# Four-layer graph network with gated messages, batch statistics and row normalisation

A Trainium2 kernel in raw Bass, and a series of changes to it. Each change is traced through the code, then its result is given.

Node features stay on chip in `feat`, a [128, 50000] buffer with channels on the partitions, while `table`, `resid` and the aggregates live in DRAM. Each step is a `phase` with its own semaphores and one instruction stream per engine, closed by `nc.clear_and_free_semaphores(sems)` and `nc.all_engine_barrier()`. `over_blocks` peels blocks 0 and 1, loops over 31 further pairs of 768-column blocks, then runs block 64 and an 80-column tail; `s` picks one of two slots, and credits of 2 posted at the start of a phase let a producer run two blocks ahead. `scatter_messages` works on tiles of 128 edges: a matmul with the equality matrix `same` adds the messages of equal destinations, duplicates are sent to spare rows from N upward, and an accumulating indirect DMA adds the totals to `agg`. The matmul phases pass blocks between the tensor, scalar and vector engines, counting blocks on one semaphore per hand-over.

## The inputs

The reference program's inputs, by name, type and shape:

~~~text
x: float32 [50000, 128]
src: int32 [50000]
dst: int32 [50000]
edge_attr_128: float32 [50000, 128]
edge_attr_64: float32 [50000, 64]
L0_gnn_W_f: float32 [128, 320]
L0_gnn_b_f: float32 [128]
L0_gnn_W_s: float32 [128, 320]
L0_gnn_b_s: float32 [128]
L0_gnn_gamma: float32 [128]
L0_gnn_beta: float32 [128]
L1_gnn_W1: float32 [3, 128, 128]
L1_gnn_b1: float32 [3, 128]
L1_gnn_g_mlp: float32 [3, 128]
L1_gnn_be_mlp: float32 [3, 128]
L1_gnn_W2: float32 [3, 128, 128]
L1_gnn_b2: float32 [3, 128]
L1_gnn_g_out: float32 [3, 128]
L1_gnn_be_out: float32 [3, 128]
~~~

## The kernel

This version passes the check below.

~~~python
import concourse.bass as bass
from concourse import mybir
from contextlib import ExitStack, contextmanager
F32 = mybir.dt.float32
I32 = mybir.dt.int32
ALU = mybir.AluOpType
ACT = mybir.ActivationFunctionType
P = 128
N = 50000
E = 50000
C = 128
D0 = 64
LAYERS = 3
EPS = 1e-5
T = 6
BLOCK = T * P
HALF = BLOCK // 2
BLOCKS = N // BLOCK
PAIRS = BLOCKS // 2
TILES = N // P
TAIL = N - TILES * P
CHUNKS = 2 * BLOCKS + 1
BANK = 512
AGG = C + 4
AGG_ROWS = N + P
assert N == E and N == BLOCKS * BLOCK + TAIL and BLOCKS % 2 == 1 and TILES == BLOCKS * T
def sbuf(nc, name, shape, dt):
    return nc.sbuf_tensor(f"{name}_{nc.next_id()}", shape, dt)
def psum(nc, name, shape, dt):
    return nc.psum_tensor(f"{name}_{nc.next_id()}", shape, dt)
@contextmanager
def phase(nc, names):
    sems = [nc.alloc_semaphore(f"{n}_{nc.next_id()}") for n in names.split()]
    with nc.Block() as block:
        yield (block, *sems)
    nc.clear_and_free_semaphores(sems)
    nc.all_engine_barrier()
class Chain:
    def __init__(self, eng, sem, at, per):
        self.eng, self.sem, self.base, self.per, self.n = eng, sem, at * per, per, 0
    def mark(self, instruction):
        instruction.then_inc(self.sem, 1)
        self.n += 1
    def wait(self):
        self.eng.wait_ge(self.sem, self.base + self.n)
    def then(self, instruction):
        self.mark(instruction)
        self.wait()
    def end(self):
        assert self.n == self.per, (self.n, self.per)
def alone(eng):
    eng.nop(nofuse=True)
def over_blocks(eng, body):
    body(0, 0, 0, T, BLOCK)
    body(1, 1, 0, T, BLOCK)
    with eng.Fori(1, PAIRS) as pair:
        body(2 * pair, 0, pair, T, BLOCK)
        body(2 * pair + 1, 1, pair, T, BLOCK)
    body(BLOCKS - 1, 0, PAIRS, T, BLOCK)
    body(BLOCKS, 1, PAIRS, 1, TAIL)
def over_tiles(eng, body):
    with eng.Fori(0, TILES) as tile:
        body(tile, P)
    body(TILES, TAIL)
def first(b):
    return isinstance(b, int) and b < 2
def halves(columns):
    return [(0, 0, HALF), (1, HALF, HALF)] if columns == BLOCK else [(0, 0, columns)]
def feat_block(feat, b, columns):
    v = feat[:, bass.ds(b * BLOCK, columns)]
    return v.rearrange("p (a c) -> p a c", a=2) if columns == BLOCK else v
def banks(ps, columns):
    return ps[:, :, 0:HALF] if columns == BLOCK else ps[:, 0, 0:columns]
def tile_in_banks(ps, j, rows, width):
    return ps[0:rows, j // 3, (j % 3) * P:(j % 3) * P + width]
def node_block(dram, b, columns):
    rows = dram[bass.ds(b * BLOCK, columns), :]
    return rows.rearrange("(t p) c -> p t c", p=P) if columns == BLOCK else rows
def node_slot(buf, s, columns):
    return buf[:, s, :, :] if columns == BLOCK else buf[0:columns, s, 0, :]
def gnn_kernel(nc, x, src, dst, edge128, edge64, w_src, w_dst, w_edge, vectors, w1, w2, out):
    ctx = ExitStack()
    with ctx:
        keep = lambda name, shape, dt=F32: ctx.enter_context(sbuf(nc, name, shape, dt))
        feat = keep("feat", [P, N])
        ident = keep("ident", [P, P])
        lower = keep("lower", [P, P])
        src_ix = keep("src_ix", [P, TILES + 1], I32)
        dst_ix = keep("dst_ix", [P, TILES + 1], I32)
        dst_f = keep("dst_f", [P, TILES + 1])
        vecs = keep("vecs", [P, vectors.shape[1]])
        scale = keep("scale", [P, 2])
        table = nc.dram_tensor("table", [N, C], F32).ap()
        resid = nc.dram_tensor("resid", [N, C], F32).ap()
        agg0 = nc.dram_tensor("agg0", [AGG_ROWS, AGG], F32).ap()
        agg1 = nc.dram_tensor("agg1", [AGG_ROWS, C], F32).ap()
        GAMMA0, BETA0 = 0, 1
        B1, GM, BM, B2, GO, BO = (lambda l, k=k: 2 + 6 * l + k for k in range(6))
        load_constants(nc, src, dst, vectors, ident, lower, src_ix, dst_ix, dst_f, vecs)
        load_nodes(nc, x, feat, ident)
        scatter_messages(nc, x, edge64, (w_src, w_dst, w_edge), ident, lower, src_ix, dst_ix, dst_f, agg0)
        add_sums(nc, agg0, feat, ident, mean=True)
        norm_stats(nc, feat, vecs, scale, GAMMA0, BETA0)
        layer_norm(nc, feat, scale, ident, x, table, resid)
        for l in range(LAYERS):
            last = l == LAYERS - 1
            scatter_messages(nc, table, edge128, None, ident, lower, src_ix, dst_ix, dst_f, agg1)
            add_sums(nc, agg1, feat, ident, mean=False)
            first_product(nc, w1[l], feat, vecs, scale, B1(l), GM(l), BM(l))
            second_product(nc, w2[l], feat, vecs, scale, B2(l), GO(l), BO(l))
            if not last:
                write_table(nc, feat, scale, ident, table)
        layer_norm(nc, feat, scale, ident, resid, out, None)
def load_constants(nc, src, dst, vectors, ident, lower, src_ix, dst_ix, dst_f, vecs):
    groups = [(g, min(P, TILES - g)) for g in range(0, TILES, P)]
    with ExitStack() as ctx:
        raw = ctx.enter_context(sbuf(nc, "raw", [P, 2, len(groups) + 1, P], I32))
        rawf = ctx.enter_context(sbuf(nc, "rawf", [P, 2, len(groups) + 1, P], F32))
        ps = ctx.enter_context(psum(nc, "ps_ix", [P, 2, BANK], F32))
        with phase(nc, "zeroed ones_done loaded rawf_done turned copied dst_done") as \
                (block, zeroed, ones_done, loaded, rawf_done, turned, copied, dst_done):
            @block.sync
            def _(sp):
                sp.wait_ge(zeroed, 1)
                n = 0
                for k, a in enumerate((src, dst)):
                    for g, (first, tiles) in enumerate(groups):
                        sp.dma_start(raw[0:tiles, k, g, :],
                                     a[first * P:(first + tiles) * P].rearrange("(t p) -> t p", p=P)).then_inc(loaded, 16)
                    sp.dma_start(raw[0:1, k, len(groups), 0:TAIL],
                                 a[TILES * P:N].rearrange("(a p) -> a p", a=1)).then_inc(loaded, 16)
                    n += len(groups) + 1
                sp.dma_start(vecs[:, :], vectors).then_inc(loaded, 16)
                sp.wait_ge(loaded, 16 * (n + 1))
            @block.gpsimd
            def _(pool):
                pool.memset(ident[:, :], 0.0).then_inc(ones_done, 1)
                pool.memset(lower[:, :], 1.0).then_inc(ones_done, 1)
                pool.wait_ge(ones_done, 2)
                pool.affine_select(out=ident[:, :], in_=ident[:, :], compare_op=ALU.not_equal, fill=1.0,
                                   base=0, pattern=[[-1, P]], channel_multiplier=1).then_inc(ones_done, 1)
                pool.affine_select(out=lower[:, :], in_=lower[:, :], compare_op=ALU.is_gt, fill=0.0,
                                   base=0, pattern=[[-1, P]], channel_multiplier=1).then_inc(ones_done, 1)
            @block.vector
            def _(dve):
                dve.memset(raw[:, :, :, :], 0).then_inc(zeroed, 1)
                dve.wait_ge(loaded, 16 * (2 * (len(groups) + 1) + 1))
                dve.tensor_copy(rawf[:, :, :, :], raw[:, :, :, :]).then_inc(rawf_done, 1)
                dve.wait_ge(turned, 1)
                dve.tensor_copy(src_ix[:, :], ps[:, 0, 0:TILES + 1]).then_inc(copied, 1)
                dve.tensor_copy(dst_ix[:, :], ps[:, 1, 0:TILES + 1]).then_inc(copied, 1)
                dve.tensor_copy(dst_f[:, :], ps[:, 1, 0:TILES + 1]).then_inc(copied, 1)
            @block.tensor
            def _(pe):
                pe.wait_ge(rawf_done, 1)
                pe.wait_ge(ones_done, 4)
                for k in range(2):
                    for g, (first, tiles) in enumerate(groups + [(TILES, 1)]):
                        last = pe.transpose(ps[:, k, first:first + tiles], rawf[0:tiles, k, g, :], ident[0:tiles, 0:tiles])
                last.then_inc(turned, 1)
def load_nodes(nc, x, feat, ident):
    with ExitStack() as ctx:
        rows = ctx.enter_context(sbuf(nc, "rows", [P, 2, T, C], F32))
        ps = [ctx.enter_context(psum(nc, f"ps_turn{s}", [P, 2, BANK], F32)) for s in range(2)]
        with phase(nc, "rows0 rows1 rows_free turned turned_free") as (block, rows0, rows1, rows_free, turned, turned_free):
            rows_loaded = (rows0, rows1)
            @block.sync
            def _(sp):
                def load(b, s, use, tiles, columns):
                    sp.wait_ge(rows_free, b + 1)
                    alone(sp)
                    sp.dma_start(node_slot(rows, s, columns), node_block(x, b, columns)).then_inc(rows_loaded[s], 16)
                over_blocks(sp, load)
            @block.tensor
            def _(pe):
                pe.sem_inc(rows_free, 2)
                def turn(b, s, use, tiles, columns):
                    pe.wait_ge(turned_free, b + 1)
                    pe.wait_ge(rows_loaded[s], use * 16 + 16)
                    n = P if columns == BLOCK else columns
                    for j in range(tiles):
                        last = pe.transpose(tile_in_banks(ps[s], j, P, n), rows[0:n, s, j, :], ident[0:n, 0:n])
                    last.then_inc(turned, 1)
                    pe.wait_ge(turned, b + 1)
                    pe.sem_inc(rows_free, 1)
                over_blocks(pe, turn)
            @block.scalar
            def _(act):
                act.sem_inc(turned_free, 2)
                def store(b, s, use, tiles, columns):
                    act.wait_ge(turned, b + 1)
                    alone(act)
                    act.activation(feat_block(feat, b, columns), banks(ps[s], columns), ACT.Copy).then_inc(turned_free, 1)
                over_blocks(act, store)
def zero_rows(nc, agg):
    rows, width = agg.shape
    words = rows * width // 16
    piece = 1
    for k in range(1, 3001):
        if words % k == 0:
            piece = k
    flat = agg.rearrange("r w -> (r w)").rearrange("(a n) -> a n", a=16)
    with ExitStack() as ctx:
        zeros = ctx.enter_context(sbuf(nc, "zeros", [16, piece], F32))
        with phase(nc, "zeros_set zeroed") as (block, zeros_set, zeroed):
            @block.vector
            def _(dve):
                dve.memset(zeros[:, :], 0.0).then_inc(zeros_set, 1)
            @block.sync
            def _(sp):
                sp.wait_ge(zeros_set, 1)
                with sp.Fori(0, words // piece) as k:
                    sp.dma_start(flat[:, bass.ds(k * piece, piece)], zeros[:, :]).then_inc(zeroed, 16)
                sp.wait_ge(zeroed, words // piece * 16)
def scatter_messages(nc, table, edges, gates, ident, lower, src_ix, dst_ix, dst_f, agg):
    zero_rows(nc, agg)
    width = agg.shape[1]
    d = edges.shape[1]
    spare = [N + 0, 1]
    with ExitStack() as ctx:
        sb = lambda name, shape, dt=F32: ctx.enter_context(sbuf(nc, name, shape, dt))
        six, dix, gix = (sb(n, [P, 1], I32) for n in ("six", "dix", "gix"))
        ds_, place, low, to, tof = (sb(n, [P, 1]) for n in ("dst_here", "place", "low", "to", "tof"))
        same, tmp = sb("same", [P, P]), sb("tmp", [P, P])
        xs, ed, msg, total = sb("xs", [P, C]), sb("ed", [P, d]), sb("msg", [P, width]), sb("total", [P, width])
        if gates:
            xd, tT = sb("xd", [P, C]), sb("tT", [P, 3, P])
            weights = sb("gate_w", [P, 3, 2 * C])
            e1, e2 = sb("e1", [P, C]), sb("e2", [P, C])
        ps_d = ctx.enter_context(psum(nc, "ps_dst", [P, BANK], F32))
        ps_m = ctx.enter_context(psum(nc, "ps_total", [P, BANK], F32))
        ps_t = ctx.enter_context(psum(nc, "ps_turned", [P, 3, P], F32))
        ps_z = ctx.enter_context(psum(nc, "ps_z", [P, 2 * C], F32))
        names = "ready wloaded indexed dst_turned edge_loaded gathered added index_made msg_made summed total_made turned turned_copied gated gate_vals vec"
        with phase(nc, names) as (block, ready, wloaded, indexed, dst_turned, edge_loaded, gathered, added, index_made,
                                  msg_made, summed, total_made, turned, turned_copied, gated, gate_vals, vec):
            @block.sync
            def _(sp):
                if gates:
                    sp.dma_start(weights[:, 0, :], gates[0]).then_inc(wloaded, 16)
                    sp.dma_start(weights[:, 1, :], gates[1]).then_inc(wloaded, 16)
                    sp.dma_start(weights[0:D0 + 1, 2, :], gates[2]).then_inc(wloaded, 16)
                def load(t, rows):
                    sp.wait_ge(indexed, t + 1)
                    alone(sp)
                    sp.dma_start(ed[0:rows, :], edges[bass.ds(t * P, rows), :]).then_inc(edge_loaded, 16)
                over_tiles(sp, load)
            @block.gpsimd
            def _(pool):
                pool.iota(gix[:, :], [[0, 1]], base=N, channel_multiplier=1).then_inc(ready, 1)
                def tile(t, rows):
                    pool.wait_ge(indexed, t + 1)
                    alone(pool)
                    pool.indirect_dma_start(xs[0:rows, :], None, table,
                                            bass.IndirectOffsetOnAxis(ap=six[0:rows, 0:1], axis=0)).then_inc(gathered, 16)
                    if gates:
                        pool.indirect_dma_start(xd[0:rows, :], None, table,
                                                bass.IndirectOffsetOnAxis(ap=dix[0:rows, 0:1], axis=0)).then_inc(gathered, 16)
                    pool.wait_ge(total_made, t + 1)
                    alone(pool)
                    pool.indirect_dma_start(agg, bass.IndirectOffsetOnAxis(ap=dix[0:rows, 0:1], axis=0),
                                            total[0:rows, :], None, compute_op=ALU.add).then_inc(added, 16)
                over_tiles(pool, tile)
            @block.tensor
            def _(pe):
                if gates:
                    pe.wait_ge(wloaded, 48)
                def tile(t, rows):
                    pe.wait_ge(indexed, t + 1)
                    pe.transpose(ps_d[0:rows, 0:rows], ds_[0:rows, 0:1].to_broadcast([rows, rows]),
                                 ident[0:rows, 0:rows]).then_inc(dst_turned, 1)
                    if gates:
                        pe.wait_ge(gathered, 32 * t + 32)
                        pe.wait_ge(edge_loaded, 16 * t + 16)
                        pe.transpose(ps_t[:, 0, 0:rows], xs[0:rows, :], ident[0:rows, 0:rows])
                        pe.transpose(ps_t[:, 1, 0:rows], xd[0:rows, :], ident[0:rows, 0:rows])
                        pe.transpose(ps_t[0:D0, 2, 0:rows], ed[0:rows, :], ident[0:rows, 0:rows]).then_inc(turned, 1)
                        pe.wait_ge(turned_copied, t + 1)
                        pe.matmul(ps_z[0:rows, :], tT[:, 0, 0:rows], weights[:, 0, :], start=True, stop=False)
                        pe.matmul(ps_z[0:rows, :], tT[:, 1, 0:rows], weights[:, 1, :], start=False, stop=False)
                        pe.matmul(ps_z[0:rows, :], tT[0:D0 + 1, 2, 0:rows], weights[0:D0 + 1, 2, :],
                                  start=False, stop=True).then_inc(gated, 1)
                    pe.wait_ge(msg_made, t + 1)
                    pe.matmul(ps_m[0:rows, 0:width], same[0:rows, 0:rows], msg[0:rows, :],
                              start=True, stop=True).then_inc(summed, 1)
                over_tiles(pe, tile)
            if gates:
                @block.scalar
                def _(act):
                    def tile(t, rows):
                        act.wait_ge(turned, t + 1)
                        act.activation(tT[:, 0:2, 0:rows], ps_t[:, 0:2, 0:rows], ACT.Copy)
                        act.activation(tT[0:D0, 2, 0:rows], ps_t[0:D0, 2, 0:rows], ACT.Copy).then_inc(turned_copied, 1)
                        act.wait_ge(gated, t + 1)
                        act.activation(e1[0:rows, :], ps_z[0:rows, 0:C], ACT.Exp, scale=-1.0)
                        act.activation(e2[0:rows, :], ps_z[0:rows, C:2 * C], ACT.Abs).then_inc(gate_vals, 1)
                        act.wait_ge(gate_vals, 3 * t + 1)
                        act.activation(e2[0:rows, :], e2[0:rows, :], ACT.Exp, scale=-1.0).then_inc(gate_vals, 1)
                        act.wait_ge(gate_vals, 3 * t + 2)
                        act.activation(e2[0:rows, :], e2[0:rows, :], ACT.Ln, bias=1.0).then_inc(gate_vals, 1)
                    over_tiles(act, tile)
            @block.vector
            def _(dve):
                dve.wait_ge(ready, 1)
                dve.tensor_copy(place[:, :], gix[:, :]).then_inc(ready, 1)
                dve.wait_ge(ready, 2)
                if gates:
                    dve.memset(tT[D0:D0 + 1, 2, :], 1.0)
                    dve.memset(msg[:, C:AGG], 1.0).then_inc(ready, 1)
                    dve.wait_ge(ready, 3)
                def tile(t, rows):
                    ch = Chain(dve, vec, t, 7 if gates else 6)
                    r = slice(0, rows)
                    dve.tensor_copy(six[r, :], src_ix[r, bass.ds(t, 1)])
                    dve.tensor_copy(dix[r, :], dst_ix[r, bass.ds(t, 1)])
                    dve.tensor_copy(ds_[r, :], dst_f[r, bass.ds(t, 1)]).then_inc(indexed, 1)
                    dve.wait_ge(dst_turned, t + 1)
                    dve.wait_ge(indexed, t + 1)
                    ch.then(dve.tensor_scalar(same[r, r], ps_d[r, r], ds_[r, 0:1], None, ALU.is_equal))
                    ch.then(dve.tensor_tensor_reduce(out=tmp[r, r], in0=same[r, r], in1=lower[r, r], scale=1.0, scalar=0.0,
                                                     op0=ALU.mult, op1=ALU.add, accum_out=low[r, :]))
                    ch.then(dve.tensor_tensor(to[r, :], place[r, :], ds_[r, :], ALU.subtract))
                    ch.then(dve.scalar_tensor_tensor(out=tof[r, :], in0=low[r, :], scalar=0.0, in1=to[r, :],
                                                     op0=ALU.is_gt, op1=ALU.mult))
                    if gates:
                        dve.wait_ge(gate_vals, 3 * t + 3)
                        ch.then(dve.scalar_tensor_tensor(out=e2[r, :], in0=ps_z[r, C:2 * C], scalar=0.0, in1=e2[r, :],
                                                         op0=ALU.max, op1=ALU.add))
                        ch.then(dve.tensor_scalar(e1[r, :], e1[r, :], 1.0, None, ALU.add))
                        ch.then(dve.reciprocal(e1[r, :], e1[r, :]))
                        dve.tensor_tensor(msg[r, 0:C], e2[r, :], e1[r, :], ALU.mult).then_inc(msg_made, 1)
                    else:
                        dve.wait_ge(gathered, 16 * t + 16)
                        dve.wait_ge(edge_loaded, 16 * t + 16)
                        ch.then(dve.tensor_tensor(tmp[r, 0:C], xs[r, :], ed[r, :], ALU.add))
                        ch.mark(dve.tensor_scalar(msg[r, :], tmp[r, 0:C], 0.0, None, ALU.max))
                        ch.wait()
                        dve.sem_inc(msg_made, 1)
                    dve.wait_ge(summed, t + 1)
                    dve.tensor_copy(total[r, :], ps_m[r, 0:width])
                    dve.tensor_tensor(dix[r, :], tof[r, :], ds_[r, :], ALU.add).then_inc(total_made, 1)
                    dve.wait_ge(added, 16 * t + 16)
                    ch.end()
                over_tiles(dve, tile)
def add_sums(nc, agg, feat, ident, mean):
    width = agg.shape[1]
    with ExitStack() as ctx:
        sb = lambda name, shape, dt=F32: ctx.enter_context(sbuf(nc, name, shape, dt))
        rows_ = sb("sum_rows", [P, width])
        cnt, rec = sb("cnt", [P, 1]), sb("rec", [P, 1])
        ps = ctx.enter_context(psum(nc, "ps_sums", [P, P], F32))
        with phase(nc, "loaded scaled turned added vec") as (block, loaded, scaled, turned, added, vec):
            @block.sync
            def _(sp):
                sp.sem_inc(added, 1)
                def load(t, rows):
                    sp.wait_ge(added, t + 1)
                    alone(sp)
                    sp.dma_start(rows_[0:rows, :], agg[bass.ds(t * P, rows), :]).then_inc(loaded, 16)
                over_tiles(sp, load)
            @block.tensor
            def _(pe):
                def tile(t, rows):
                    pe.wait_ge(scaled, t + 1)
                    pe.transpose(ps[:, 0:rows], rows_[0:rows, 0:C], ident[0:rows, 0:rows]).then_inc(turned, 1)
                over_tiles(pe, tile)
            @block.vector
            def _(dve):
                def tile(t, rows):
                    r = slice(0, rows)
                    dve.wait_ge(loaded, 16 * t + 16)
                    if mean:
                        ch = Chain(dve, vec, t, 3)
                        ch.then(dve.tensor_scalar(cnt[r, :], rows_[r, C:C + 1], 1.0, None, ALU.max))
                        ch.then(dve.reciprocal(rec[r, :], cnt[r, :]))
                        ch.then(dve.tensor_scalar(rows_[r, 0:C], rows_[r, 0:C], rec[r, 0:1], None, ALU.mult))
                        ch.end()
                    dve.sem_inc(scaled, 1)
                    dve.wait_ge(turned, t + 1)
                    here = feat[:, bass.ds(t * P, rows)]
                    dve.tensor_tensor(here, here, ps[:, 0:rows], ALU.add).then_inc(added, 1)
                over_tiles(dve, tile)
def batch_scale(dve, act_sem, var_sem, chain, stats, mv, scale, vecs, gamma, beta, bias=None):
    chain.then(dve.bn_aggr(mv[:, 0:2], stats[:, :, :].rearrange("p a b -> p (a b)")))
    dve.tensor_scalar(mv[:, 1:2], mv[:, 1:2], EPS, None, ALU.add).then_inc(var_sem, 1)
    dve.wait_ge(act_sem, 1)
    chain.then(dve.reciprocal(mv[:, 3:4], mv[:, 2:3]))
    chain.then(dve.tensor_tensor(scale[:, 0:1], mv[:, 3:4], vecs[:, gamma:gamma + 1], ALU.mult))
    if bias is not None:
        chain.then(dve.tensor_tensor(mv[:, 0:1], mv[:, 0:1], vecs[:, bias:bias + 1], ALU.add))
    chain.then(dve.tensor_tensor(mv[:, 3:4], mv[:, 0:1], scale[:, 0:1], ALU.mult))
    dve.tensor_tensor(scale[:, 1:2], vecs[:, beta:beta + 1], mv[:, 3:4], ALU.subtract)
def root_of(act, act_sem, var_sem, mv):
    act.wait_ge(var_sem, 1)
    act.activation(mv[:, 2:3], mv[:, 1:2], ACT.Sqrt).then_inc(act_sem, 1)
def norm_stats(nc, feat, vecs, scale, gamma, beta):
    with ExitStack() as ctx:
        stats = ctx.enter_context(sbuf(nc, "stats", [P, CHUNKS, 6], F32))
        mv = ctx.enter_context(sbuf(nc, "mv", [P, 4], F32))
        with phase(nc, "taken root var vec") as (block, taken, root, var, vec):
            @block.vector
            def _(dve):
                def take(b, s, use, tiles, columns):
                    for c, at, w in halves(columns):
                        dve.bn_stats(stats[:, bass.ds(2 * b + c, 1), :].rearrange("p a b -> p (a b)"),
                                     feat[:, bass.ds(b * BLOCK + at, w)]).then_inc(taken, 1)
                over_blocks(dve, take)
                dve.wait_ge(taken, CHUNKS)
                batch_scale(dve, root, var, Chain(dve, vec, 0, 4), stats, mv, scale, vecs, gamma, beta)
            @block.scalar
            def _(act):
                root_of(act, root, var, mv)
def first_product(nc, w, feat, vecs, scale, bias, gamma, beta):
    with ExitStack() as ctx:
        stats = ctx.enter_context(sbuf(nc, "stats", [P, CHUNKS, 6], F32))
        mv = ctx.enter_context(sbuf(nc, "mv", [P, 4], F32))
        w_sb = ctx.enter_context(sbuf(nc, "w_sb", [P, C], F32))
        ps = [ctx.enter_context(psum(nc, f"ps_h{s}", [P, 2, BANK], F32)) for s in range(2)]
        with phase(nc, "w_loaded product taken stored root var vec") as (block, w_loaded, product, taken, stored, root, var, vec):
            @block.sync
            def _(sp):
                sp.dma_start(w_sb[:, :], w).then_inc(w_loaded, 16)
            @block.tensor
            def _(pe):
                pe.wait_ge(w_loaded, 16)
                def multiply(b, s, use, tiles, columns):
                    pe.wait_ge(stored, b + 1)
                    for c, at, n in halves(columns):
                        last = pe.matmul(ps[s][:, c, 0:n], w_sb[:, :], feat[:, bass.ds(b * BLOCK + at, n)], start=True, stop=True)
                    last.then_inc(product, 1)
                over_blocks(pe, multiply)
            @block.scalar
            def _(act):
                act.sem_inc(stored, 2)
                def store(b, s, use, tiles, columns):
                    act.wait_ge(product, b + 1)
                    alone(act)
                    act.activation(feat_block(feat, b, columns), banks(ps[s], columns), ACT.Identity,
                                   bias=vecs[:, bias:bias + 1]).then_inc(stored, 1)
                over_blocks(act, store)
                root_of(act, root, var, mv)
            @block.vector
            def _(dve):
                def take(b, s, use, tiles, columns):
                    dve.wait_ge(stored, b + 3)
                    alone(dve)
                    for c, at, n in halves(columns):
                        last = dve.bn_stats(stats[:, bass.ds(2 * b + c, 1), :].rearrange("p a b -> p (a b)"),
                                            feat[:, bass.ds(b * BLOCK + at, n)])
                    last.then_inc(taken, 1)
                over_blocks(dve, take)
                dve.wait_ge(taken, BLOCKS + 1)
                batch_scale(dve, root, var, Chain(dve, vec, 0, 4), stats, mv, scale, vecs, gamma, beta)
def second_product(nc, w, feat, vecs, scale, bias, gamma, beta):
    with ExitStack() as ctx:
        stats = ctx.enter_context(sbuf(nc, "stats", [P, CHUNKS, 6], F32))
        mv = ctx.enter_context(sbuf(nc, "mv", [P, 4], F32))
        w_sb = ctx.enter_context(sbuf(nc, "w_sb", [P, C], F32))
        hidden = ctx.enter_context(sbuf(nc, "hidden", [P, 2, BLOCK], F32))
        ps = [ctx.enter_context(psum(nc, f"ps_h{s}", [P, 2, BANK], F32)) for s in range(2)]
        with phase(nc, "w_loaded made product used root var vec") as (block, w_loaded, made, product, used, root, var, vec):
            @block.sync
            def _(sp):
                sp.dma_start(w_sb[:, :], w).then_inc(w_loaded, 16)
            @block.scalar
            def _(act):
                def make(b, s, use, tiles, columns):
                    act.wait_ge(product, b + 1)
                    alone(act)
                    act.activation(hidden[:, s, 0:columns], feat[:, bass.ds(b * BLOCK, columns)], ACT.Relu,
                                   bias=scale[:, 1:2], scale=scale[:, 0:1]).then_inc(made, 1)
                over_blocks(act, make)
                root_of(act, root, var, mv)
            @block.tensor
            def _(pe):
                pe.wait_ge(w_loaded, 16)
                pe.sem_inc(product, 2)
                def multiply(b, s, use, tiles, columns):
                    pe.wait_ge(used, b + 1)
                    pe.wait_ge(made, b + 1)
                    for c, at, n in halves(columns):
                        last = pe.matmul(ps[s][:, c, 0:n], w_sb[:, :], hidden[:, s, at:at + n], start=True, stop=True)
                    last.then_inc(product, 1)
                over_blocks(pe, multiply)
            @block.vector
            def _(dve):
                dve.sem_inc(used, 2)
                def take(b, s, use, tiles, columns):
                    dve.wait_ge(product, b + 3)
                    alone(dve)
                    for c, at, n in halves(columns):
                        dve.bn_stats(stats[:, bass.ds(2 * b + c, 1), :].rearrange("p a b -> p (a b)"), ps[s][:, c, 0:n])
                    dve.tensor_scalar(feat_block(feat, b, columns), banks(ps[s], columns), vecs[:, bias:bias + 1], None,
                                      ALU.add).then_inc(used, 1)
                over_blocks(dve, take)
                dve.wait_ge(used, 2 + BLOCKS + 1)
                batch_scale(dve, root, var, Chain(dve, vec, 0, 5), stats, mv, scale, vecs, gamma, beta, bias)
def write_table(nc, feat, scale, ident, table):
    with ExitStack() as ctx:
        new = ctx.enter_context(sbuf(nc, "new", [P, 2, BLOCK], F32))
        rows = ctx.enter_context(sbuf(nc, "rows", [P, 2, T, C], F32))
        ps = [ctx.enter_context(psum(nc, f"ps_turn{s}", [P, 2, BANK], F32)) for s in range(2)]
        with phase(nc, "made kept turned rows_made written0 written1") as \
                (block, made, kept, turned, rows_made, written0, written1):
            written = (written0, written1)
            @block.scalar
            def _(act):
                def make(b, s, use, tiles, columns):
                    act.wait_ge(turned, b + 1)
                    act.wait_ge(kept, b + 1)
                    alone(act)
                    act.activation(new[:, s, 0:columns], feat[:, bass.ds(b * BLOCK, columns)], ACT.Relu,
                                   bias=scale[:, 1:2], scale=scale[:, 0:1]).then_inc(made, 1)
                over_blocks(act, make)
            @block.gpsimd
            def _(pool):
                pool.sem_inc(kept, 2)
                def copy(b, s, use, tiles, columns):
                    pool.wait_ge(made, b + 1)
                    alone(pool)
                    pool.tensor_copy(feat[:, bass.ds(b * BLOCK, columns)], new[:, s, 0:columns]).then_inc(kept, 1)
                over_blocks(pool, copy)
            @block.tensor
            def _(pe):
                pe.sem_inc(turned, 2)
                def turn(b, s, use, tiles, columns):
                    pe.wait_ge(rows_made, b + 1)
                    pe.wait_ge(made, b + 1)
                    n = P if columns == BLOCK else columns
                    for j in range(tiles):
                        last = pe.transpose(tile_in_banks(ps[s], j, n, P), new[:, s, j * P:j * P + n], ident[:, :])
                    last.then_inc(turned, 1)
                over_blocks(pe, turn)
            @block.vector
            def _(dve):
                dve.sem_inc(rows_made, 2)
                def store(b, s, use, tiles, columns):
                    dve.wait_ge(turned, b + 3)
                    if not first(b):
                        dve.wait_ge(written[s], use * 16)
                    rows_of(dve.tensor_copy, rows, s, ps[s], columns).then_inc(rows_made, 1)
                over_blocks(dve, store)
            @block.sync
            def _(sp):
                def write(b, s, use, tiles, columns):
                    sp.wait_ge(rows_made, b + 3)
                    alone(sp)
                    sp.dma_start(node_block(table, b, columns), node_slot(rows, s, columns)).then_inc(written[s], 16)
                over_blocks(sp, write)
                for s in range(2):
                    sp.wait_ge(written[s], 16 * (PAIRS + 1))
def rows_of(copy, rows, s, ps, columns):
    if columns == BLOCK:
        return copy(rows[:, s, :, :].rearrange("p (a j) c -> p a (j c)", a=2), ps[:, :, 0:HALF])
    return copy(rows[0:columns, s, 0, :], ps[0:columns, 0, 0:C])
def layer_norm(nc, feat, scale, ident, skip, out, also):
    with ExitStack() as ctx:
        sb = lambda name, shape, dt=F32: ctx.enter_context(sbuf(nc, name, shape, dt))
        normed = sb("normed", [P, 2, BLOCK])
        rows = sb("rows", [P, 2, T, C])
        stats = sb("row_stats", [P, T, 6])
        mv = sb("row_mv", [P, T, 2])
        root, rec = sb("row_root", [P, T]), sb("row_rec", [P, T])
        ps = [ctx.enter_context(psum(nc, f"ps_turn{s}", [P, 2, BANK], F32)) for s in range(2)]
        back = [ctx.enter_context(psum(nc, f"ps_back{s}", [P, 2, BANK], F32)) for s in range(2)]
        stores = 2 if also is not None else 1
        with phase(nc, "made turned loaded0 loaded1 summed var_made root_made rows_made turned_back feat_stored written0 written1 vec") as \
                (block, made, turned, loaded0, loaded1, summed, var_made, root_made, rows_made, turned_back,
                 feat_stored, written0, written1, vec):
            loaded, written = (loaded0, loaded1), (written0, written1)
            @block.sync
            def _(sp):
                def load(b, s, use, tiles, columns):
                    if not first(b):
                        sp.wait_ge(written[s], use * 16 * stores)
                        alone(sp)
                    if also is not None:
                        sp.wait_ge(turned_back, b + 1)
                        alone(sp)
                    sp.dma_start(node_slot(rows, s, columns), node_block(skip, b, columns)).then_inc(loaded[s], 16)
                over_blocks(sp, load)
            @block.scalar
            def _(act):
                act.sem_inc(feat_stored, 2)
                def make(b, s, use, tiles, columns):
                    act.wait_ge(turned, b + 1)
                    alone(act)
                    act.activation(normed[:, s, 0:columns], feat[:, bass.ds(b * BLOCK, columns)], ACT.Identity,
                                   bias=scale[:, 1:2], scale=scale[:, 0:1]).then_inc(made, 1)
                    act.wait_ge(var_made, b + 1)
                    act.activation(root[:, 0:tiles], mv[:, 0:tiles, 1], ACT.Sqrt).then_inc(root_made, 1)
                    if also is not None:
                        act.wait_ge(turned_back, b + 3)
                        alone(act)
                        act.activation(feat_block(feat, b, columns), banks(back[s], columns), ACT.Copy).then_inc(feat_stored, 1)
                over_blocks(act, make)
            @block.tensor
            def _(pe):
                pe.sem_inc(turned, 2)
                pe.sem_inc(turned_back, 2)
                def turn(b, s, use, tiles, columns):
                    pe.wait_ge(summed, b + 1)
                    pe.wait_ge(made, b + 1)
                    n = P if columns == BLOCK else columns
                    for j in range(tiles):
                        last = pe.transpose(tile_in_banks(ps[s], j, n, P), normed[:, s, j * P:j * P + n], ident[:, :])
                    last.then_inc(turned, 1)
                    if also is not None:
                        pe.wait_ge(feat_stored, b + 1)
                        pe.wait_ge(rows_made, b + 1)
                        for j in range(tiles):
                            last = pe.transpose(tile_in_banks(back[s], j, P, n), rows[0:n, s, j, :], ident[0:n, 0:n])
                        last.then_inc(turned_back, 1)
                over_blocks(pe, turn)
            @block.vector
            def _(dve):
                dve.sem_inc(summed, 2)
                def norm(b, s, use, tiles, columns):
                    n = P if columns == BLOCK else columns
                    ch = Chain(dve, vec, b, 4)
                    dve.wait_ge(loaded[s], use * 16 + 16)
                    dve.wait_ge(turned, b + 3)
                    add = lambda o, i: dve.tensor_tensor(o, o, i, ALU.add)
                    rows_of(add, rows, s, ps[s], columns).then_inc(summed, 1)
                    dve.wait_ge(summed, b + 3)
                    for j in range(tiles):
                        last = dve.bn_stats(stats[0:n, j, :], rows[0:n, s, j, :])
                    ch.then(last)
                    alone(dve)
                    for j in range(tiles):
                        last = dve.bn_aggr(mv[0:n, j, :], stats[0:n, j, :])
                    ch.then(last)
                    dve.tensor_scalar(mv[0:n, 0:tiles, 1], mv[0:n, 0:tiles, 1], EPS, None, ALU.add).then_inc(var_made, 1)
                    dve.wait_ge(root_made, b + 1)
                    ch.then(dve.reciprocal(rec[0:n, 0:tiles], root[0:n, 0:tiles]))
                    for j in range(tiles):
                        last = dve.tensor_scalar(rows[0:n, s, j, :], rows[0:n, s, j, :], mv[0:n, j, 0:1], rec[0:n, j:j + 1],
                                                 ALU.subtract, ALU.mult)
                    ch.then(last)
                    dve.sem_inc(rows_made, 1)
                    ch.end()
                over_blocks(dve, norm)
            @block.gpsimd
            def _(pool):
                def write(b, s, use, tiles, columns):
                    pool.wait_ge(rows_made, b + 1)
                    alone(pool)
                    pool.dma_start(node_block(out, b, columns), node_slot(rows, s, columns)).then_inc(written[s], 16)
                    if also is not None:
                        pool.dma_start(node_block(also, b, columns), node_slot(rows, s, columns)).then_inc(written[s], 16)
                over_blocks(pool, write)
                for s in range(2):
                    pool.wait_ge(written[s], 16 * stores * (PAIRS + 1))
def kernel(**inputs):
    import numpy as _np
    import concourse.bacc as _bacc
    from concourse import mybir as _mybir
    from concourse.bass_utils import run_bass_kernel_spmd as _run
    get = lambda name: _np.asarray(inputs[name])
    both = _np.concatenate([get("L0_gnn_W_f"), get("L0_gnn_W_s")], axis=0).T
    biases = _np.concatenate([get("L0_gnn_b_f"), get("L0_gnn_b_s")])[None, :]
    vectors = [get("L0_gnn_gamma"), get("L0_gnn_beta")]
    for l in range(LAYERS):
        vectors += [get(f"L1_gnn_{n}")[l] for n in ("b1", "g_mlp", "be_mlp", "b2", "g_out", "be_out")]
    arrays = {
        "x": get("x"), "src": get("src"), "dst": get("dst"),
        "edge128": get("edge_attr_128"), "edge64": get("edge_attr_64"),
        "w_src": both[C:2 * C], "w_dst": both[0:C], "w_edge": _np.concatenate([both[2 * C:], biases], axis=0),
        "vectors": _np.stack(vectors, axis=1), "w1": get("L1_gnn_W1"), "w2": get("L1_gnn_W2"),
    }
    arrays = {f"in_{k}": _np.ascontiguousarray(v) for k, v in arrays.items()}
    nc = _bacc.Bacc("TRN2", target_bir_lowering=False, num_devices=1, dynamic_dma_scratch_size=8192)
    args = [nc.dram_tensor(k, v.shape, _mybir.dt.from_np(v.dtype), kind="ExternalInput").ap() for k, v in arrays.items()]
    out = nc.dram_tensor("out", [N, C], F32, kind="ExternalOutput").ap()
    gnn_kernel(nc, *args, out)
    r = _run(nc, [arrays], core_ids=[0])
    return r.results[0]["out"]
~~~

## The check

Each version is built for the chip and then run in the instruction-level simulator with its race detector on. The run must end, and the outputs must be finite and agree with the reference within bounds. A version can fail by a data race (a PSUM bank conflict among them), a semaphore race, a deadlock, NaN or inf, wrong values, a read of memory that it has not written, or a refusal by the build. The simulator fills memory that was never written with NaN and refuses most reads of bytes that still belong to an earlier tile.

## Change 1, to the kernel above

~~~diff
--- before.py
+++ after.py
@@ -62,8 +62,6 @@
     with eng.Fori(0, TILES) as tile:
         body(tile, P)
     body(TILES, TAIL)
-def first(b):
-    return isinstance(b, int) and b < 2
 def halves(columns):
     return [(0, 0, HALF), (1, HALF, HALF)] if columns == BLOCK else [(0, 0, columns)]
 def feat_block(feat, b, columns):
@@ -536,8 +534,7 @@
                 dve.sem_inc(rows_made, 2)
                 def store(b, s, use, tiles, columns):
                     dve.wait_ge(turned, b + 3)
-                    if not first(b):
-                        dve.wait_ge(written[s], use * 16)
+                    dve.wait_ge(written[s], use * 16)
                     rows_of(dve.tensor_copy, rows, s, ps[s], columns).then_inc(rows_made, 1)
                 over_blocks(dve, store)
             @block.sync
@@ -571,9 +568,8 @@
             @block.sync
             def _(sp):
                 def load(b, s, use, tiles, columns):
-                    if not first(b):
-                        sp.wait_ge(written[s], use * 16 * stores)
-                        alone(sp)
+                    sp.wait_ge(written[s], use * 16 * stores)
+                    alone(sp)
                     if also is not None:
                         sp.wait_ge(turned_back, b + 1)
                         alone(sp)
~~~

The helper `first` is removed, so `store` in `write_table` and `load` in `layer_norm` now wait on `written[s]` for every block, the first two included. Two things are to be checked: whether the waits for blocks 0 and 1 ask for a value that `written[s]` already holds, and whether each later threshold covers every DMA that read the previous contents of that `rows` slot.

`over_blocks` calls `body(0, 0, 0, T, BLOCK)` and `body(1, 1, 0, T, BLOCK)`, so `use` is 0 for both. `use * 16` in `store` and `use * 16 * stores` in `load` are then 0, and `written[s]` starts its phase at 0. Both waits are met at once; the extra `alone(sp)` is a nop.

In `write_table` each block puts one DMA of +16 on `written[s]`. Ahead of a block with `use` u, that slot has carried exactly u blocks, so 16u is the sum of all their increments; block 64 asks for 512 after 32 blocks. The slot's next DMA waits on `rows_made` from the `store` still waiting, so it cannot fill the count early.

In `layer_norm`, `write` issues one DMA to `out` and a second to `also` where that exists, which is `stores`, 1 or 2. The threshold is again the full sum, and the slot's next write depends, through `loaded[s]` and `rows_made`, on the waiting load. Every DMA that read the old rows has finished; the tensor engine's reads stay covered by the wait on `turned_back`.

Verdict: it passes the check.

Result: the version passed the check.

## Change 2, on top of change 1

~~~diff
--- before.py
+++ after.py
@@ -51,9 +51,7 @@
 def alone(eng):
     eng.nop(nofuse=True)
 def over_blocks(eng, body):
-    body(0, 0, 0, T, BLOCK)
-    body(1, 1, 0, T, BLOCK)
-    with eng.Fori(1, PAIRS) as pair:
+    with eng.Fori(0, PAIRS) as pair:
         body(2 * pair, 0, pair, T, BLOCK)
         body(2 * pair + 1, 1, pair, T, BLOCK)
     body(BLOCKS - 1, 0, PAIRS, T, BLOCK)
@@ -62,6 +60,8 @@
     with eng.Fori(0, TILES) as tile:
         body(tile, P)
     body(TILES, TAIL)
+def first(b):
+    return isinstance(b, int) and b < 2
 def halves(columns):
     return [(0, 0, HALF), (1, HALF, HALF)] if columns == BLOCK else [(0, 0, columns)]
 def feat_block(feat, b, columns):
@@ -534,7 +534,8 @@
                 dve.sem_inc(rows_made, 2)
                 def store(b, s, use, tiles, columns):
                     dve.wait_ge(turned, b + 3)
-                    dve.wait_ge(written[s], use * 16)
+                    if not first(b):
+                        dve.wait_ge(written[s], use * 16)
                     rows_of(dve.tensor_copy, rows, s, ps[s], columns).then_inc(rows_made, 1)
                 over_blocks(dve, store)
             @block.sync
~~~

`over_blocks` now runs the first two blocks inside its `Fori` loop, and `first` returns to guard the `written[s]` wait in `write_table`. Two things are to be checked: whether the `written[s]` wait emitted for a loop-variable `b` asks for zero when `pair` is 0, and whether the loop from 0 gives every engine the same blocks, slots and semaphore counts as the peeled form.

Inside the loop `b` is `2 * pair` or `2 * pair + 1`, built from the `Fori` variable and so not a Python `int`. `first(b)` is therefore false and `dve.wait_ge(written[s], use * 16)` is emitted in the loop body with `use` equal to `pair`. At pair 0 it asks for 0, which the phase's fresh `written[s]` holds. The two calls after the loop pass 64 and 65, both not below 2, so they also wait, for 32 * 16 = 512, the sum of 32 earlier DMAs on each slot.

`PAIRS` is 32, so the loop covers blocks 0 to 63. Pair 0 gives (0, slot 0, use 0) and (1, slot 1, use 0), the arguments of the removed calls. Every engine that handles blocks walks the same `over_blocks`, so all still see 66 blocks and 33 per slot. The closing `sp.wait_ge(written[s], 16 * (PAIRS + 1))` asks for 528, which 33 DMAs supply. In `norm_stats`, 65 full blocks give two chunks each and the tail one, so `taken` reaches `CHUNKS`, 131.

Verdict: it passes the check.

Result: the version passed the check.

## Change 3, on top of change 1

~~~diff
--- before.py
+++ after.py
@@ -51,9 +51,7 @@
 def alone(eng):
     eng.nop(nofuse=True)
 def over_blocks(eng, body):
-    body(0, 0, 0, T, BLOCK)
-    body(1, 1, 0, T, BLOCK)
-    with eng.Fori(1, PAIRS) as pair:
+    with eng.Fori(0, PAIRS) as pair:
         body(2 * pair, 0, pair, T, BLOCK)
         body(2 * pair + 1, 1, pair, T, BLOCK)
     body(BLOCKS - 1, 0, PAIRS, T, BLOCK)
~~~

`over_blocks` drops its two peeled calls and starts its `Fori` loop at pair 0, so blocks 0 and 1 run in the loop. Two things are to be checked: whether each block is still visited once with the same `b`, `s` and `use`, and whether thresholds computed from the loop variable, such as `use * 16 * stores` on `written[s]`, are satisfiable when `pair` is 0.

`PAIRS` is 65 // 2 = 32, so `eng.Fori(0, PAIRS)` runs pairs 0 to 31 and visits blocks 0 to 63. Pair 0 calls `body` with b 0, s 0, use 0 and then b 1, s 1, use 0, the values that the two removed calls passed. Blocks 64 and 65 follow with use 32. That is 66 visits in rising order, 33 per slot, on every engine that walks `over_blocks`.

At pair 0, `use * 16 * stores` in `load` and `use * 16` in `store` are 0, and `written[s]` starts its phase at 0. Thresholds of `b + 1` are 1 and 2 there: `sp.wait_ge(turned_back, b + 1)` is met by `pe.sem_inc(turned_back, 2)`, and the scalar engine's `turned` waits in `make` by `pe.sem_inc(turned, 2)`. Thresholds of `b + 3`, such as the vector engine's on `turned`, ask for 2 credits plus the real work on blocks 0 to `b`. At pair 1 the load asks for 16 * `stores`, which block 0 or 1 has put on its slot. Each wait is met by earlier work.

Verdict: it passes the check.

Result: the version passed the check.

## Change 4, on top of change 3

~~~diff
--- before.py
+++ after.py
@@ -420,6 +420,7 @@
             def _(pe):
                 pe.wait_ge(w_loaded, 16)
                 def multiply(b, s, use, tiles, columns):
+                    pe.wait_ge(taken, b + 1)
                     pe.wait_ge(stored, b + 1)
                     for c, at, n in halves(columns):
                         last = pe.matmul(ps[s][:, c, 0:n], w_sb[:, :], feat[:, bass.ds(b * BLOCK + at, n)], start=True, stop=True)
~~~

In `first_product`, `multiply` gains a wait for `taken` to reach `b + 1` ahead of its wait on `stored`. Two things are to be checked: whether the `stored` credit that `act` posts at the start lets `product`, `stored` and `taken` all advance from block 0, and whether `bn_stats` in `take` reads a block of `feat` only after the activation has written it.

`act.sem_inc(stored, 2)` sets `stored` to 2 before any `store`. That satisfies `pe.wait_ge(stored, b + 1)` at blocks 0 and 1, which ask for 1 and 2. It does not satisfy `take`, whose `dve.wait_ge(stored, b + 3)` asks for 3 at block 0, so it needs one finished `store`. `taken` has no credit of its own: it starts at 0 and grows only at the end of `take`.

At pair 0 the streams therefore block in a ring. The tensor engine waits for `taken` 1 and sees 0, ahead of its first matmul. The vector engine would add that 1 but waits for `stored` 3 and sees 2. The scalar engine would add the third but waits for `product` 1 and sees 0, and `product` is first raised by the last matmul of block 0.

The read of `feat` is properly ordered: `b + 3` is the 2 credits plus the activations of blocks 0 to b, each counted by its own `then_inc(stored, 1)`. That ordering is also the link that closes the ring, and the phase deadlocks.

Verdict: it deadlocks.

Result: the version deadlocked.

~~~text
DeadlockException: Deadlock detected!
simulate(): machine quiescent with 5 timeline(s) still parked — deadlock:
  Core 0: ACT waits for PE, PE waits for DVE, DVE waits for ACT.
  The program has branches, so an instruction said to be still to come may never run.
  Core 0: ACT is stuck at I-1827 (EventSemaphore, just before kernel.py:435): product_1749 (Sem101) is 0 and must be >= 1. PE I-1786 (Matmult, kernel.py:426) would add 1, but comes 4 instructions after I-1772, where PE is stuck; 3 more instructions would add to it.
  Core 0: PE is stuck at I-1772 (EventSemaphore, just before kernel.py:426): taken_1750 (Sem102) is 0 and must be >= 1. DVE I-1884 (BNStats, kernel.py:445) would add 1, but comes 6 instructions after I-1868, where DVE is stuck; 3 more instructions would add to it.
[cut]
~~~

## Change 5, on top of change 3

~~~diff
--- before.py
+++ after.py
@@ -34,7 +34,6 @@
     with nc.Block() as block:
         yield (block, *sems)
     nc.clear_and_free_semaphores(sems)
-    nc.all_engine_barrier()
 class Chain:
     def __init__(self, eng, sem, at, per):
         self.eng, self.sem, self.base, self.per, self.n = eng, sem, at * per, per, 0
@@ -420,6 +419,7 @@
             def _(pe):
                 pe.wait_ge(w_loaded, 16)
                 def multiply(b, s, use, tiles, columns):
+                    pe.wait_ge(taken, b + 1)
                     pe.wait_ge(stored, b + 1)
                     for c, at, n in halves(columns):
                         last = pe.matmul(ps[s][:, c, 0:n], w_sb[:, :], feat[:, bass.ds(b * BLOCK + at, n)], start=True, stop=True)
@@ -567,10 +567,9 @@
             def _(sp):
                 def load(b, s, use, tiles, columns):
                     sp.wait_ge(written[s], use * 16 * stores)
-                    alone(sp)
                     if also is not None:
                         sp.wait_ge(turned_back, b + 1)
-                        alone(sp)
+                    alone(sp)
                     sp.dma_start(node_slot(rows, s, columns), node_block(skip, b, columns)).then_inc(loaded[s], 16)
                 over_blocks(sp, load)
             @block.scalar
~~~

The change removes `all_engine_barrier` from `phase`, adds a wait on `taken` to `multiply` in `first_product`, and leaves one `alone(sp)` after the waits in `layer_norm`'s `load`. Two things are to be checked: whether semaphore clearing stays ordered before any engine's use of the next phase's semaphores, and whether `taken` can reach `b + 1` before `multiply` issues block `b`.

A phase ends with `nc.clear_and_free_semaphores(sems)`, and the next `phase` allocates from what was freed: `load_constants` returns seven, `load_nodes` takes five. The engines run separate streams, and the deleted `nc.all_engine_barrier()` was the line that held them behind the clear. `load_constants` gives the scalar engine no body at all, and in `load_nodes` that engine opens with `act.sem_inc(turned_free, 2)`, which waits for nothing.

So the increment is unordered against the clear. If the 2 lands first and the clear follows, `turned_free` is 0. The tensor engine then stands at `pe.wait_ge(turned_free, b + 1)` needing 1, and `store`, the only other source, waits for `turned` from that same engine. This is a race on a real counter.

The second place is also broken. `taken` reaches 1 only after `take` sees `stored` 3, which needs `product` 1 from the matmul behind the new wait. But `first_product` runs inside the layer loop, many phases after `load_nodes`, so the race on `turned_free` is met first.

Verdict: it fails with a semaphore race.

Result: the version failed with a semaphore race.

~~~text
SemaphoreRace: Activation (I-237) increments semaphore 104:turned_free_139 from 0 to 2 but is not ordered after Pool (I-131), which cleared it: on hardware the increment may land before that and be discarded.
~~~
